# A change to a kernel

A Trainium2 kernel in Tile. Each change is traced through the code before it is run; then its result is given, and at the end why.

## The inputs

The reference program's inputs, by name, type and shape:

~~~text
L0_attn_x: float32 [4, 512, 1024]
L0_attn_w_qkv: float32 [1536, 1024]
L0_attn_b_qkv: float32 [1536]
L0_attn_w_o: float32 [1024, 1024]
L0_attn_b_o: float32 [1024]
L0_ffn_gate_w: float32 [8, 1024]
L0_ffn_base_w: float32 [1024, 1024]
L0_ffn_base_b: float32 [1024]
L0_ffn_lora_A: float32 [8, 16, 1024]
L0_ffn_lora_B: float32 [8, 1024, 16]
~~~

## The kernel

This version passes the check below.

~~~python
import heapq
import math
from contextlib import ExitStack
from functools import partial
import concourse.bass as bass
import concourse.tile as tile
from concourse import mybir
from concourse.masks import make_causal_mask, make_identity
from concourse._compat import with_exitstack
F32 = mybir.dt.float32
AF = mybir.ActivationFunctionType
ALU = mybir.AluOpType
AX = mybir.AxisListType
P = 128
HEADS, KV_HEADS, HD = 32, 8, 32
GROUP = HEADS // KV_HEADS
E, R = 8, 16
LORA_SCALE = 2.0
EPS = 1e-5
MASKED = -1e30
QUADS = P // HD
SIGNAL = 0.1
FILL = 0.3
TILING = 0.4
PAIRED = 0.55
SAFE = 0.6
class Task:
    def __init__(self, at=None):
        self.at, self.then = at, []
    def finish(self, at):
        self.at = at
        then, self.then = self.then, []
        for f in then:
            f()
class Slots:
    def __init__(self, n):
        self.free, self.queue = [0.0] * n, []
    def take(self):
        task = Task()
        if self.free and not self.queue:
            task.finish(heapq.heappop(self.free))
        else:
            self.queue.append(task)
        return task
    def give(self, at):
        if self.queue:
            self.queue.pop(0).finish(at)
        else:
            heapq.heappush(self.free, at)
class Op:
    def __init__(self, urgent, **on):
        self.urgent, self.on = urgent, on
        self.ready = self.seq = self.resume = None
class Step:
    def __init__(self, us, issue, needs=(), bank=False, soon=()):
        self.us, self.issue, self.needs = us, issue, list(needs) + list(soon)
        self.tiled = False
        self.bank, self.soon = bank, soon
        self.done = Task()
class Order:
    ENGINES = ("dve", "act", "pool", "sp")
    def __init__(self, banks):
        self.now = self.at = 0.0
        self.free = dict.fromkeys(self.ENGINES, 0.0)
        self.waiting = {e: [] for e in self.ENGINES}
        self.seq = 0
        self.banks = banks
    def start(self, chain, at=0.0):
        task = Task()
        self._go_on(chain, task, at)
        return task
    def _go_on(self, chain, task, at):
        outer, self.at = self.at, at
        self._goes_on(chain, task, at)
        self.at = outer
    def _goes_on(self, chain, task, at):
        what = next(chain, None)
        if what is None:
            task.finish(at)
        elif isinstance(what, Op):
            self.seq += 1
            what.ready, what.seq = at, self.seq
            what.resume = partial(self._go_on, chain, task)
            for e in what.on:
                self.waiting[e].append(what)
        elif isinstance(what, float):
            self._go_on(chain, task, at + what)
        else:
            tasks = [what] if isinstance(what, Task) else what
            left = [t for t in tasks if t.at is None]
            if not left:
                self._go_on(chain, task, max([at] + [t.at for t in tasks]))
                return
            count = [len(left)]
            def one_more():
                count[0] -= 1
                if not count[0]:
                    self._go_on(chain, task, max([at] + [t.at for t in tasks]))
            for t in left:
                t.then.append(one_more)
    def _next(self):
        best = None
        for e in self.ENGINES:
            ops = self.waiting[e]
            if not ops:
                continue
            start = max(self.free[e], min(op.ready for op in ops))
            op = min(
                (op for op in ops if op.ready <= start + 1e-9), key=lambda op: (op.urgent, op.seq)
            )
            us = op.on[e][0]
            sooner = [
                o for o in ops if o.urgent < op.urgent and o.ready < start + us / 2
            ]
            if sooner:
                op = min(sooner, key=lambda o: (o.ready, o.seq))
                start = max(self.free[e], op.ready)
            if best is None or start < best[0]:
                best = (start, e, op)
        return best
    def run(self, until):
        while True:
            what = self._next()
            if what is None or what[0] > until:
                return
            start, e, op = what
            for other in op.on:
                self.waiting[other].remove(op)
            us, issue = op.on[e]
            issue()
            self.free[e] = start + us
            op.resume(start + us + SIGNAL)
    def _ready(self, step):
        at = 0.0
        for t in step.needs:
            if t.at is None:
                return None
            at = max(at, t.at)
        if step.bank:
            if not self.banks.free:
                return None
            at = max(at, self.banks.free[0])
        return at
    def _take(self, step):
        if step.bank:
            heapq.heappop(self.banks.free)
        step.issue()
    def _choice(self, scores, values, lanes):
        later, ready = [], []
        score = scores[0] if scores else None
        pairs = (
            score is not None
            and values
            and values[0].tiled
            and all(t.at is not None for t in score.needs if t not in score.soon)
        )
        for lane in lanes:
            at = self._ready(lane[0])
            if at is None:
                continue
            later.append(at)
            if at <= self.now:
                if lane is values and pairs:
                    ready.append(lane)
                elif at + SAFE <= self.now:
                    return lane, None
                else:
                    ready.insert(0 if not ready or ready[0] is values else len(ready), lane)
        if ready:
            return ready[0], None
        what = self._next()
        if what is not None:
            later.append(max(what[0], self.now + 1e-6))
        if not later:
            raise RuntimeError("TensorE's work cannot go on")
        return None, min(later)
    def tensor(self, scores, urgent, values, dense):
        while True:
            self.run(self.now)
            dense = [lane for lane in dense if lane]
            lanes = [lane for lane in [scores, *urgent, values] if lane]
            lanes += sorted(dense, key=lambda lane: lane[0].bank)
            if not lanes:
                break
            lane, at = self._choice(scores, values, lanes)
            if lane is None:
                self.now = at
                continue
            steps = [lane.pop(0)]
            us = steps[0].us + TILING * steps[0].tiled
            if lane is scores and values and values[0].tiled:
                at = self._ready(values[0])
                if at is not None and at <= self.now:
                    steps.append(values.pop(0))
                    us = steps[0].us + steps[1].us + PAIRED
            for step in steps:
                self._take(step)
            self.now += us
            for step in steps:
                step.done.finish(self.now + FILL)
        self.run(float("inf"))
@with_exitstack
def kernel_body(
    ctx: ExitStack,
    tc: tile.TileContext,
    x: bass.AP,
    w_qkv: bass.AP,
    b_qkv: bass.AP,
    w_o: bass.AP,
    b_o: bass.AP,
    w_gl: bass.AP,
    w_base: bass.AP,
    b_base: bass.AP,
    w_lora: bass.AP,
    rope: bass.AP,
    out: bass.AP,
):
    nc = tc.nc
    NT, D = x.shape
    S = rope.shape[0]
    NQ = S // P
    ND = D // P
    NH = D // 512
    T = NT // P
    QKV = w_qkv.shape[1]
    KVD = KV_HEADS * HD
    NKT = KVD // P
    GL = E + E * R
    PSUM = bass.MemoryType.PSUM
    QSCALE = 1.0 / math.sqrt(HD)
    BANKS, SOFT = 4, 8
    const = ctx.enter_context(tc.tile_pool(name="const", bufs=1))
    xpool = ctx.enter_context(tc.tile_pool(name="xpool", bufs=1))
    acts = ctx.enter_context(tc.tile_pool(name="acts", bufs=3))
    ropes = ctx.enter_context(tc.tile_pool(name="ropes", bufs=1))
    qpool = ctx.enter_context(tc.tile_pool(name="qpool", bufs=3))
    kvpool = ctx.enter_context(tc.tile_pool(name="kvpool", bufs=3))
    soft = ctx.enter_context(tc.tile_pool(name="soft", bufs=SOFT))
    small = ctx.enter_context(tc.tile_pool(name="small", bufs=2))
    ps_sc = ctx.enter_context(tc.tile_pool(name="ps_sc", bufs=1, space=PSUM))
    ps = ctx.enter_context(tc.tile_pool(name="ps", bufs=BANKS, space=PSUM))
    ctx.enter_context(tc.manual_schedule())
    banks = Slots(BANKS)
    soft_slots, act_slots = Slots(SOFT), Slots(3)
    qT_slots, kT_slots, raw_slots, turn_slots = Slots(3), Slots(3), Slots(2), Slots(1)
    xa_slots, y_slots, w_slots = Slots(1), Slots(1), Slots(2)
    order = Order(banks)
    start = order.start
    def dve(us, urgent, issue):
        return Op(urgent, dve=(us, issue))
    def act(us, urgent, issue):
        return Op(urgent, act=(us, issue))
    def pool(us, urgent, issue):
        return Op(urgent, pool=(us, issue))
    def sp(us, issue):
        return Op(0, sp=(us, issue))
    def copy(n, out, in_):
        return Op(
            0,
            act=(0.15 + n * 0.00085, lambda: nc.scalar.copy(out(), in_())),
            dve=(0.15 + n * 0.00105, lambda: nc.vector.tensor_copy(out(), in_())),
        )
    ident = const.tile([P, P], F32, name="ident")
    make_identity(nc, ident)
    cmask = const.tile([P, P], F32, name="cmask")
    make_causal_mask(nc, cmask, MASKED)
    earlier = const.tile([P, E, E], F32, name="earlier")
    nc.gpsimd.memset(earlier, 1.0)
    nc.gpsimd.affine_select(
        out=earlier,
        in_=earlier,
        compare_op=ALU.is_gt,
        fill=0.0,
        base=0,
        pattern=[[1, E], [-1, E]],
        channel_multiplier=0,
    )
    neg_half = const.tile([P, 1], F32, name="neg_half")
    nc.gpsimd.memset(neg_half, -0.5)
    wqkv_sb = const.tile([P, ND, QKV], F32, name="wqkv_sb")
    rope_sb = const.tile([P, NQ, 2, HD], F32, name="rope_sb")
    bqkv_sb = const.tile([P, QKV], F32, name="bqkv_sb")
    wo_sb = const.tile([P, ND, D], F32, name="wo_sb")
    bo_sb = const.tile([P, D], F32, name="bo_sb")
    wgl_sb = const.tile([P, ND, GL], F32, name="wgl_sb")
    wbase_sb = const.tile([P, ND, D], F32, name="wbase_sb")
    wlora_sb = const.tile([P, D], F32, name="wlora_sb")
    bbase_sb = const.tile([P, D], F32, name="bbase_sb")
    LANDS = 2.0
    RATE = 370.0
    loaded = {}
    def load(name, kb, out, in_):
        loaded[name] = Task()
        return name, kb, out, in_
    def chunks(name, w_sb, w, at, n):
        return [
            load(
                (name, at, c),
                P * n * 4 / 1024,
                w_sb[:, c, at : at + n],
                w[c * P : (c + 1) * P, at : at + n],
            )
            for c in range(ND)
        ]
    def loads(what):
        def lands(name):
            yield LANDS
            loaded[name].finish(order.at)
        for name, kb, out, in_ in what:
            yield sp(kb / RATE, lambda: nc.sync.dma_start(out=out, in_=in_))
            start(lands(name), order.at)
    class Norm:
        def __init__(self, name, urgent):
            self.name, self.urgent = name, urgent
            self.stats = None
        def half(self, src, h):
            if self.stats is None:
                self.stats = small.tile([P, NH, 6], F32, tag="stats", name=f"stats_{self.name}")
            cols = slice(h * 512, (h + 1) * 512)
            yield dve(
                0.69,
                self.urgent,
                lambda: nc.vector.bn_stats(out=self.stats[:, h, :], in_=src()[:, cols]),
            )
        def scale(self):
            name = self.name
            def aggr():
                self.mv = small.tile([P, 2], F32, tag="mv", name=f"mv_{name}")
                nc.vector.bn_aggr(out=self.mv, in_=self.stats)
            def eps():
                self.veps = small.tile([P, 1], F32, tag="veps", name=f"veps_{name}")
                nc.vector.tensor_scalar_add(self.veps, self.mv[:, 1:2], EPS)
            def root():
                self.rstd = small.tile([P, 1], F32, tag="rstd", name=f"rstd_{name}")
                nc.gpsimd.tensor_tensor(out=self.rstd, in0=self.veps, in1=neg_half, op=ALU.pow)
            yield dve(0.2, self.urgent, aggr)
            yield dve(0.15, self.urgent, eps)
            yield pool(0.6, 0, root)
        def apply(self, dst, src, h):
            cols = slice(h * 512, (h + 1) * 512)
            yield dve(
                0.7,
                self.urgent,
                lambda: nc.vector.tensor_scalar(
                    dst()[:, cols],
                    src()[:, cols],
                    self.mv[:, 0:1],
                    self.rstd,
                    ALU.subtract,
                    ALU.mult,
                ),
            )
    def add_half(y, z, h, urgent, either=False):
        cols = slice(h * 512, (h + 1) * 512)
        def issue(engine):
            engine.tensor_tensor(out=y()[:, cols], in0=y()[:, cols], in1=z()[:, cols], op=ALU.add)
        on = {"pool": (1.3, partial(issue, nc.gpsimd))}
        if either:
            on["dve"] = (0.7, partial(issue, nc.vector))
        yield Op(urgent, **on)
    def transposes(dst, src, halves, name, slot):
        steps, ready = [], []
        for h in range(NH):
            ready.append(Task())
            def issue(h=h):
                pt = ps.tile([P, 4, P], F32, tag="ps", name=f"pt_{name}_{h}")
                for c in range(4):
                    at = (4 * h + c) * P
                    nc.tensor.transpose(pt[:, c, :], src()[:, at : at + P], ident)
                def end():
                    yield step.done
                    yield copy(512, lambda: dst()[:, 4 * h : 4 * h + 4, :], lambda: pt)
                    banks.give(order.at)
                    ready[h].finish(order.at)
                step = steps_of[h]
                start(end(), order.now)
            steps.append(Step(0.44, issue, [halves[h], slot], bank=True))
        steps_of = list(steps)
        return steps, ready
    def project(lhsT, w_sb, at, n, name, needs, take, more=None):
        acc = []
        steps = []
        def issue(c):
            if not acc:
                acc.append(ps.tile([P, 512], F32, tag="ps", name=f"acc_{name}"))
            last = c == ND - (more is None)
            nc.tensor.matmul(
                acc[0][:, :n],
                lhsT=lhsT()[:, c, :] if c < ND else more[0](),
                rhs=w_sb[:, c, at : at + n] if c < ND else more[1][:, at : at + n],
                start=(c == 0),
                stop=last,
            )
            if last:
                start(take(acc[0], steps_of[c].done), order.now)
        for c in range(ND + (more is not None)):
            us = 0.858 if n == 512 else 0.24
            steps.append(Step(us, partial(issue, c), needs[c], bank=(c == 0)))
        steps_of = list(steps)
        return steps
    def rotated(acc, b_at, n, i, name, urgent, hold):
        nh, half = n // HD, HD // 2
        yield raw_slots.take()
        raw = ropes.tile([P, 512], F32, tag="raw", bufs=2, name=f"raw_{name}")
        yield dve(
            0.1 + n * 0.00115,
            0,
            lambda: nc.vector.tensor_add(raw[:, :n], acc[:, :n], bqkv_sb[:, b_at : b_at + n]),
        )
        banks.give(order.at)
        yield turn_slots.take()
        turn = ropes.tile([P, 512], F32, tag="turn", name=f"turn_{name}")
        raw3, turn3 = (a[:, :n].rearrange("p (h d) -> p h d", d=HD) for a in (raw, turn))
        for a, b in ((0, half), (half, 0)):
            sin = rope_sb[:, i, 1, a : a + half].unsqueeze(1).to_broadcast([P, nh, half])
            yield dve(
                0.1 + n * 0.00065,
                urgent,
                lambda: nc.vector.tensor_tensor(
                    out=turn3[:, :, a : a + half],
                    in0=raw3[:, :, b : b + half],
                    in1=sin,
                    op=ALU.mult,
                ),
            )
        cos = rope_sb[:, i, 0, :].unsqueeze(1).to_broadcast([P, nh, HD])
        yield pool(
            0.2 + n * 0.0021,
            1,
            lambda: nc.gpsimd.tensor_tensor(out=raw3, in0=raw3, in1=cos, op=ALU.mult),
        )
        yield dve(
            0.1 + n * 0.0012,
            urgent,
            lambda: nc.vector.tensor_add(raw[:, :n], raw[:, :n], turn[:, :n]),
        )
        turn_slots.give(order.at)
        hold.append(raw)
    class Sequence:
        def __init__(self, b):
            self.kT = [None] * NKT
            self.kT_taken = [kT_slots.take() for _ in range(NKT)]
            self.has_k, self.v, self.has_v = {}, {}, {}
            self.b = b
            self.left = [NQ * GROUP] * NKT
        def k_tile(self, kt):
            if self.kT[kt] is None:
                self.kT[kt] = kvpool.tile([P, S], F32, tag="kT", name=f"kT_{self.b}_{kt}")
            return self.kT[kt]
    class Tokens:
        def __init__(self, t):
            self.t, self.i = t, t % NQ
            self.qT, self.has_q = {}, [Task() for _ in range(NH)]
            self.has_y, self.h_half = Task(), [Task() for _ in range(NH)]
            self.aT, self.has_aT = None, [Task() for _ in range(ND)]
            self.aT_taken, self.o_done, self.q_done = Task(), Task(), Task()
            self.low_done, self.hT_taken = Task(), Task()
            self.q_left = [GROUP] * NH
            self.seq = None
    class Job:
        def __init__(self, tok, name, has_k=True, has_q=True):
            self.tok, self.name, self.has_k, self.has_q = tok, name, has_k, has_q
            self.issued, self.in_x = Task(), [Task() for _ in range(NH)]
            self.xn = self.xnT = self.after = None
    tokens = [Tokens(t) for t in range(T)]
    first = T - NQ
    line = tokens[:first] + tokens[first + 1 :] + [tokens[first]]
    jobs = [Job(tok, f"{tok.t}", has_q=tok.t != first) for tok in tokens]
    jobs.append(Job(tokens[first], f"{first}q", has_k=False))
    for n, tok in enumerate(line):
        tok.before = line[n - 1] if n else None
        tok.last = n == T - 1
    def load_x(job):
        yield xa_slots.take()
        if job is not jobs[0]:
            yield has_wk
        rows = slice(job.tok.t * P, (job.tok.t + 1) * P)
        job.xn = xpool.tile([P, D], F32, tag="xa", name=f"xa_{job.name}")
        def lands(h):
            yield LANDS
            job.in_x[h].finish(order.at)
        for h in range(NH):
            cols = slice(h * 512, (h + 1) * 512)
            yield sp(
                P * 512 * 4 / 1024 / RATE,
                lambda: nc.sync.dma_start(out=job.xn[:, cols], in_=x[rows, cols]),
            )
            start(lands(h), order.at)
        job.issued.finish(order.at)
    def load_y(tok):
        last = tok.last
        yield (xa_slots if last else y_slots).take()
        yield has_wqkv
        def issue():
            tag = "xa" if last else "y"
            tok.y = xpool.tile([P, D], F32, tag=tag, name=f"y_{tok.t}")
            nc.sync.dma_start(out=tok.y, in_=x[tok.t * P : (tok.t + 1) * P, :])
        yield sp(P * D * 4 / 1024 / RATE, issue)
        yield LANDS
        tok.has_y.finish(order.at)
    def qkv(job, has_k, has_q):
        tok = job.tok
        t, i, seq = tok.t, tok.i, tok.seq
        norm = Norm(f"1_{job.name}", 3)
        halves = [Task() for _ in range(NH)]
        def normed():
            for h in range(NH):
                yield job.in_x[h]
                yield from norm.half(lambda: job.xn, h)
            yield from norm.scale()
            for h in range(NH):
                yield from norm.apply(lambda: job.xn, lambda: job.xn, h)
                halves[h].finish(order.at)
        start(normed())
        def xnT():
            if job.xnT is None:
                job.xnT = acts.tile([P, ND, P], F32, tag="actT", name=f"T_xn_{job.name}")
            return job.xnT
        taken = Task()
        def take_slot():
            if job.after is not None:
                yield job.after.aT_taken
            yield act_slots.take()
            taken.finish(order.at)
        start(take_slot())
        turns, ready = transposes(xnT, lambda: job.xn, halves, f"xn_{job.name}", taken)
        def free_x():
            yield [s.done for s in turns]
            xa_slots.give(order.at)
            if job is jobs[-1]:
                start(load_y(line[-1]), order.at)
        start(free_x())
        def take_kv(acc, done):
            yield done
            if not has_q:
                act_slots.give(order.at)
            has_v = seq.has_v[i]
            def v_issue():
                seq.v[i] = kvpool.tile([P, KVD], F32, tag="v", bufs=6, name=f"v_{t}")
                nc.vector.tensor_add(
                    seq.v[i], acc[:, KVD : 2 * KVD], bqkv_sb[:, D + KVD : D + 2 * KVD]
                )
            yield dve(0.41, 0, v_issue)
            has_v.finish(order.at)
            yield from rotated(acc, D, KVD, i, f"k_{t}", 2, raw_k)
            k_ready.finish(order.at)
        def turn_k():
            pt = ps.tile([P, 4, P], F32, tag="ps", name=f"pt_k_{t}")
            for kt in range(NKT):
                nc.tensor.transpose(pt[:, kt, :], raw_k[0][:, kt * P : (kt + 1) * P], ident)
            def end():
                yield step_k.done
                raw_slots.give(order.at)
                for kt in range(NKT):
                    yield copy(
                        P,
                        lambda: seq.k_tile(kt)[:, i * P : (i + 1) * P],
                        lambda: pt[:, kt, :],
                    )
                banks.give(order.at)
                seq.has_k[i].finish(order.at)
            start(end(), order.now)
        raw_k, k_ready = [], Task()
        step_k = Step(0.23, turn_k, [k_ready] + seq.kT_taken, bank=True)
        raw_q, q_ready = [[] for _ in range(NH)], [Task() for _ in range(NH)]
        def take_q(h, acc, done):
            yield done
            if h == NH - 1:
                act_slots.give(order.at)
            yield from rotated(acc, h * 512, 512, i, f"q_{t}_{h}", 2, raw_q[h])
            yield qT_slots.take()
            q_ready[h].finish(order.at)
        def turn_q(h):
            pt = ps.tile([P, 4, P], F32, tag="ps", name=f"pt_q_{t}_{h}")
            for c in range(4):
                nc.tensor.transpose(pt[:, c, :], raw_q[h][0][:, c * P : (c + 1) * P], ident)
            def end():
                yield steps_q[h].done
                raw_slots.give(order.at)
                tok.qT[h] = qpool.tile([P, 4, P], F32, tag="qT", name=f"qT_{t}_{h}")
                yield act(
                    0.6, 0, lambda: nc.scalar.activation(tok.qT[h], pt, AF.Copy, scale=QSCALE)
                )
                banks.give(order.at)
                tok.has_q[h].finish(order.at)
            start(end(), order.now)
        steps_q = [Step(0.44, partial(turn_q, h), [q_ready[h]], bank=True) for h in range(NH)]
        def needs(at, n):
            return [
                [ready[c // 4]] + ([loaded["qkv", at, c]] if not t else []) for c in range(ND)
            ]
        def take_aT():
            yield tok.has_q
            yield act_slots.take()
            tok.aT_taken.finish(order.at)
        products, turned = [], []
        if has_k:
            products += project(
                xnT, wqkv_sb, D, 2 * KVD, f"kv_{t}", needs(D, 2 * KVD), take_kv
            )
            turned.append(step_k)
        if has_q:
            for h in range(NH):
                products += project(
                    xnT,
                    wqkv_sb,
                    h * 512,
                    512,
                    f"q_{t}_{h}",
                    needs(h * 512, 512),
                    partial(take_q, h),
                )
            turned += steps_q
            start(take_aT())
        return turns, products, turned
    def attention_out(tok):
        t = tok.t
        norms = Norm(f"2_{t}", 2), Norm(f"3_{t}", 2)
        halves = [Task() for _ in range(NH)]
        summed = [Task() for _ in range(NH)]
        slot = Task()
        def w():
            if not hasattr(tok, "w"):
                tok.w = xpool.tile([P, D], F32, tag="wide", bufs=2, name=f"w_{t}")
            return tok.w
        def take_slot():
            if tok.before is not None:
                yield tok.before.o_done
            yield w_slots.take()
            slot.finish(order.at)
        start(take_slot())
        def take(h, acc, done):
            yield done
            if h == NH - 1:
                act_slots.give(order.at)
                tok.o_done.finish(order.at)
            cols = slice(h * 512, (h + 1) * 512)
            yield dve(0.69, 0, lambda: nc.vector.tensor_add(w()[:, cols], acc, bo_sb[:, cols]))
            banks.give(order.at)
            yield from norms[0].half(w, h)
            halves[h].finish(order.at)
        def sum_half(h):
            yield from norms[0].apply(w, w, h)
            yield from add_half(lambda: tok.y, w, h, 1, tok.last)
            yield from norms[1].half(lambda: tok.y, h)
            summed[h].finish(order.at)
        def rest():
            yield halves
            yield tok.has_y
            yield from norms[0].scale()
            for h in range(NH):
                start(sum_half(h), order.at)
            yield summed
            yield from norms[1].scale()
            for h in range(NH):
                yield from norms[1].apply(w, lambda: tok.y, h)
                tok.h_half[h].finish(order.at)
        start(rest())
        first = [loaded["o", 0, c] for c in range(ND)]
        steps = []
        for h in range(NH):
            needs = [
                ([tok.has_aT[ND - 2], slot] if not c else [tok.has_aT[c]])
                + ([first[c]] if not t else [])
                for c in range(ND)
            ]
            steps += project(
                lambda: tok.aT, wo_sb, h * 512, 512, f"o_{t}_{h}", needs, partial(take, h)
            )
        return steps
    def gate(t, logits_ps, w):
        lg = small.tile([P, E], F32, tag="lg", name=f"lg_{t}")
        yield dve(0.16, 2, lambda: nc.vector.tensor_copy(lg, logits_ps))
        nmax = small.tile([P, 1], F32, tag="gmax", name=f"gmax_{t}")
        yield dve(0.16, 2, lambda: nc.vector.tensor_reduce(nmax, lg, AX.X, ALU.max, negate=True))
        own = lg.unsqueeze(2).to_broadcast([P, E, E])
        other = lg.unsqueeze(1).to_broadcast([P, E, E])
        ex = small.tile([P, E], F32, tag="ex", name=f"ex_{t}")
        def exps():
            yield act(0.3, 1, lambda: nc.scalar.activation(ex, lg, AF.Exp, bias=nmax))
        has_ex = start(exps(), order.at)
        above = small.tile([P, E, E], F32, tag="above", bufs=1, name=f"above_{t}")
        tied = small.tile([P, E, E], F32, tag="tied", bufs=1, name=f"tied_{t}")
        rank = small.tile([P, E], F32, tag="rank", name=f"rank_{t}")
        for us, issue in (
            (0.3, lambda: nc.vector.tensor_tensor(out=above, in0=other, in1=own, op=ALU.is_gt)),
            (0.3, lambda: nc.vector.tensor_tensor(out=tied, in0=other, in1=own, op=ALU.is_equal)),
            (0.3, lambda: nc.vector.tensor_tensor(out=tied, in0=tied, in1=earlier, op=ALU.mult)),
            (0.3, lambda: nc.vector.tensor_tensor(out=above, in0=above, in1=tied, op=ALU.add)),
            (0.22, lambda: nc.vector.tensor_reduce(rank, above, AX.X, ALU.add)),
        ):
            yield dve(us, 2, issue)
        yield has_ex
        total = small.tile([P, 1], F32, tag="gtot", name=f"gtot_{t}")
        yield dve(
            0.25,
            2,
            lambda: nc.vector.scalar_tensor_tensor(
                w, rank, 2.0, ex, ALU.is_lt, ALU.mult, accum_out=total
            ),
        )
        yield dve(0.16, 2, lambda: nc.vector.reciprocal(total, total))
        yield dve(
            0.23,
            2,
            lambda: nc.vector.tensor_scalar(w, w, total, LORA_SCALE, ALU.mult, ALU.mult),
        )
    def ffn(tok):
        t = tok.t
        def hT():
            if not hasattr(tok, "hT"):
                tok.hT = acts.tile([P, ND, P], F32, tag="actT", name=f"T_h_{t}")
            return tok.hT
        taken = Task()
        def take_slot():
            yield tok.h_half[0]
            yield act_slots.take()
            taken.finish(order.at)
            tok.hT_taken.finish(order.at)
        start(take_slot())
        turns, ready = transposes(hT, lambda: tok.w, tok.h_half, f"h_{t}", taken)
        low_in = Task()
        def take_gl(gl, done):
            yield done
            w = small.tile([P, E], F32, tag="w", name=f"w_{t}")
            yield from gate(t, gl[:, :E], w)
            tok.low = small.tile([P, E, R], F32, tag="low", bufs=1, name=f"low_{t}")
            yield dve(
                0.29,
                2,
                lambda: nc.vector.tensor_tensor(
                    out=tok.low,
                    in0=gl[:, E:GL].rearrange("p (e r) -> p e r", r=R),
                    in1=w.unsqueeze(2).to_broadcast([P, E, R]),
                    op=ALU.mult,
                ),
            )
            banks.give(order.at)
            low_in.finish(order.at)
        def turn_low():
            pt = ps.tile([P, 4, P], F32, tag="ps", name=f"pt_low_{t}")
            nc.tensor.transpose(pt[:, 0, :], tok.low.rearrange("p e r -> p (e r)"), ident)
            def end():
                yield step_low.done
                tok.lowT = small.tile([P, P], F32, tag="lowT", bufs=1, name=f"lowT_{t}")
                yield copy(P, lambda: tok.lowT, lambda: pt[:, 0, :])
                banks.give(order.at)
                tok.low_done.finish(order.at)
            start(end(), order.now)
        step_low = Step(0.11, turn_low, [low_in], bank=True)
        norm = Norm(f"4_{t}", 3)
        halves = [Task() for _ in range(NH)]
        added, out_halves = [Task() for _ in range(NH)], [Task() for _ in range(NH)]
        def take(n, acc, done):
            yield done
            cols = slice(n * 512, (n + 1) * 512)
            yield dve(
                0.69, 0, lambda: nc.vector.tensor_add(tok.w[:, cols], acc, bbase_sb[:, cols])
            )
            banks.give(order.at)
            yield from norm.half(lambda: tok.w, n)
            halves[n].finish(order.at)
        def out_half(h):
            yield from norm.apply(lambda: tok.w, lambda: tok.w, h)
            yield from add_half(lambda: tok.y, lambda: tok.w, h, 2, tok.last)
            added[h].finish(order.at)
            cols = slice(h * 512, (h + 1) * 512)
            yield sp(
                0.7,
                lambda: nc.sync.dma_start(
                    out=out[t * P : (t + 1) * P, cols], in_=tok.y[:, cols]
                ),
            )
            yield LANDS
            out_halves[h].finish(order.at)
        def rest():
            yield halves
            act_slots.give(order.at)
            yield from norm.scale()
            for h in range(NH):
                start(out_half(h), order.at)
            yield added
            w_slots.give(order.at)
            yield out_halves
            if not tok.last:
                y_slots.give(order.at)
        start(rest())
        def needs(name, at, more=()):
            return [
                [ready[c // 4]] + ([loaded[name, at, c]] if not t else []) for c in range(ND)
            ] + list(more)
        gl = project(
            hT,
            wgl_sb,
            0,
            GL,
            f"gl_{t}",
            [[r, loaded["gl"]] if not t else [r] for r in (ready[c // 4] for c in range(ND))],
            take_gl,
        )
        f = [
            project(
                hT,
                wbase_sb,
                n * 512,
                512,
                f"f_{t}_{n}",
                needs("base", 0, [[tok.low_done] + ([loaded["lora"]] if not t else [])]),
                partial(take, n),
                more=(lambda: tok.lowT, wlora_sb),
            )
            for n in range(NH)
        ]
        return turns, gl + f[0][:ND] + f[1][:2] + f[0][ND:] + f[1][2:], [step_low]
    class Group:
        def __init__(self, tok, at, n):
            self.tok, self.seq, self.at, self.n = tok, tok.seq, at, n
            self.kt = at // GROUP
            self.name = f"{tok.t}_{at}"
            self.parts = 2 if self.tok in line[-2:] else 1
            self.exps, self.normed = [Task() for _ in range(QUADS)], [Task() for _ in range(QUADS)]
            self.pr, self.prT = [None] * QUADS, [None] * QUADS
            self.has_prT = [Task() for _ in range(QUADS)]
    def scores(g):
        tok, seq = g.tok, g.seq
        i, n = tok.i, (tok.i + 1) * P
        sc = ps_sc.tile([P, QUADS, 512], F32, tag="sc", name=f"sc_{g.name}")
        for c in range(g.n):
            for r in range(QUADS):
                rows = slice(r * HD, (r + 1) * HD)
                nc.tensor.matmul(
                    sc[:, r, c * n : (c + 1) * n],
                    lhsT=tok.qT[g.kt][rows, (g.at + c) % GROUP, :],
                    rhs=seq.kT[g.kt][rows, :n],
                    start=True,
                    stop=True,
                )
        sc4 = sc[:, :, : g.n * n].rearrange("p r (c k) -> p r c k", c=g.n)
        nmax = small.tile([P, QUADS, GROUP], F32, tag="nmax", name=f"nmax_{g.name}")
        total = small.tile([P, QUADS, GROUP], F32, tag="total", name=f"total_{g.name}")
        rtot = small.tile([P, QUADS, GROUP], F32, tag="rtot", name=f"rtot_{g.name}")
        def quadrant(r):
            yield soft_slots.take()
            pr = soft.tile([P, GROUP, P], F32, tag="soft", name=f"pr_{g.name}_{r}")
            pr = g.pr[r] = pr.rearrange("p a b -> p (a b)")
            for c in range(g.n):
                yield act(
                    0.42 + n * 0.00092,
                    1,
                    lambda: nc.scalar.activation(
                        pr[:, c * n : (c + 1) * n],
                        sc4[:, r, c, :],
                        AF.Exp,
                        bias=nmax[:, r, c : c + 1],
                        accum_out=total[:, r, c : c + 1],
                    ),
                )
            g.exps[r].finish(order.at)
            yield dve(0.17, 1, lambda: nc.vector.reciprocal(rtot[:, r, : g.n], total[:, r, : g.n]))
            for c in range(g.n):
                yield pool(
                    0.3 + n * 0.00085,
                    1,
                    lambda: nc.gpsimd.tensor_scalar(
                        pr[:, c * n : (c + 1) * n],
                        pr[:, c * n : (c + 1) * n],
                        rtot[:, r, c : c + 1],
                        1.0,
                        ALU.mult,
                        ALU.mult,
                    ),
                )
            g.normed[r].finish(order.at)
        def softmax():
            yield g.scored.done
            tok.q_left[g.kt] -= g.n
            if not tok.q_left[g.kt]:
                qT_slots.give(order.at)
            seq.left[g.kt] -= g.n
            if not seq.left[g.kt]:
                kT_slots.give(order.at)
            q = QUADS // g.parts
            for r0 in range(0, QUADS, q):
                some = slice(r0, r0 + q)
                diag = sc4[:, some, :, i * P : n]
                yield dve(
                    0.15 + q * g.n * 0.135,
                    1,
                    lambda: nc.vector.tensor_tensor(
                        out=diag,
                        in0=diag,
                        in1=cmask.unsqueeze(1).unsqueeze(1).to_broadcast([P, q, g.n, P]),
                        op=ALU.add,
                    ),
                )
                yield dve(
                    0.15 + q * g.n * n * 0.00105,
                    1,
                    lambda: nc.vector.tensor_reduce(
                        nmax[:, some, : g.n], sc4[:, some], AX.X, ALU.max, negate=True
                    ),
                )
                for r in range(r0, r0 + q):
                    start(quadrant(r), order.at)
        start(softmax(), order.now)
    def turn(g, r):
        m = g.n * (g.tok.i + 1)
        pt = ps.tile([P, 4, P], F32, tag="ps", name=f"pt_p_{g.name}_{r}")
        for j in range(m):
            nc.tensor.transpose(pt[:, j, :], g.pr[r][:, j * P : (j + 1) * P], ident)
        def end():
            yield g.turned[r].done
            soft_slots.give(order.at)
            yield soft_slots.take()
            prT = g.prT[r] = soft.tile([P, NQ, P], F32, tag="soft", name=f"prT_{g.name}_{r}")
            yield copy(m * P, lambda: prT[:, :m, :], lambda: pt[:, :m, :])
            banks.give(order.at)
            g.has_prT[r].finish(order.at)
        start(end(), order.now)
    def values(g):
        tok, i = g.tok, g.tok.i
        if tok.aT is None:
            tok.aT = acts.tile([P, ND, P], F32, tag="actT", name=f"aT_{tok.t}")
        av = ps.tile([P, GROUP, P], F32, tag="ps", name=f"av_{g.name}")
        for c in range(g.n):
            for j in range(i + 1):
                for r in range(QUADS):
                    head = g.kt * GROUP + r
                    nc.tensor.matmul(
                        av[r * HD : (r + 1) * HD, c, :],
                        lhsT=g.seq.v[j][:, head * HD : (head + 1) * HD],
                        rhs=g.prT[r][:, c * (i + 1) + j, :],
                        start=(j == 0),
                        stop=(j == i),
                    )
        def end():
            yield g.valued.done
            for r in range(QUADS):
                soft_slots.give(order.at)
            yield copy(
                g.n * P, lambda: tok.aT[:, g.at : g.at + g.n, :], lambda: av[:, : g.n, :]
            )
            banks.give(order.at)
            for c in range(g.n):
                tok.has_aT[g.at + c].finish(order.at)
        start(end(), order.now)
    has_wk, has_wqkv = Task(), Task()
    def all_loads():
        q = chunks("qkv", wqkv_sb, w_qkv, 0, D)
        rotate = [
            load("rope", 128, rope_sb, rope.rearrange("(i p) a d -> p i a d", p=P)),
            load("bqkv", 768, bqkv_sb, b_qkv.broadcast_to([P, QKV])),
        ]
        early = chunks("qkv", wqkv_sb, w_qkv, D, 2 * KVD) + q[:2] + rotate + q[2:4]
        then = q[4:]
        for c in range(ND):
            loaded["qkv", 512, c] = loaded["qkv", 0, c]
        late = (
            chunks("o", wo_sb, w_o, 0, D)
            + [
                load("bo", 512, bo_sb, b_o.broadcast_to([P, D])),
                load("gl", 544, wgl_sb, w_gl.rearrange("(c p) e -> p c e", p=P)),
            ]
            + chunks("base", wbase_sb, w_base, 0, D)
            + [
                load("lora", 512, wlora_sb, w_lora),
                load("bbase", 512, bbase_sb, b_base.broadcast_to([P, D])),
            ]
        )
        def chain():
            yield jobs[0].issued
            yield from loads(early)
            has_wk.finish(order.at)
            yield jobs[1].issued
            yield from loads(then)
            has_wqkv.finish(order.at)
            yield from loads(late)
        start(chain())
    all_loads()
    sequences = [Sequence(b) for b in range(T // NQ)]
    for tok in tokens:
        tok.seq = sequences[tok.t // NQ]
        tok.seq.has_k[tok.i], tok.seq.has_v[tok.i] = Task(), Task()
    for n, job in enumerate(jobs):
        at = line.index(job.tok) if job.has_q else n
        job.after = line[at - 1] if at > 2 else line[0] if at == 2 else None
        start(load_x(job))
    for tok in line[:-1]:
        start(load_y(tok))
    score_lane, value_lane, turn_lanes, dense_lanes = [], [], [], []
    groups = []
    for tok in line:
        n = min(GROUP, NQ // (tok.i + 1))
        groups += [Group(tok, at, n) for at in range(0, ND, n)]
    *groups, g0, g1 = groups
    groups.insert(len(groups) - 1, g1)
    groups.insert(len(groups) - 3, g0)
    for k, g in enumerate(groups):
        tok = g.tok
        blocks = g.n * (tok.i + 1)
        needs = [tok.has_q[g.kt]] + [tok.seq.has_k[i] for i in range(tok.i + 1)]
        soon = groups[k - 1].exps if k else []
        if k > 1:
            needs += [s.done for s in groups[k - 2].turned]
        g.scored = Step(0.218 * blocks, partial(scores, g), needs, soon=soon)
        g.turned = [
            Step(0.109 * blocks, partial(turn, g, r), [g.normed[r]], bank=True)
            for r in range(QUADS)
        ]
        needs = g.has_prT + [tok.seq.has_v[i] for i in range(tok.i + 1)] + [tok.aT_taken]
        g.valued = Step(0.218 * blocks, partial(values, g), needs, bank=True)
        g.scored.tiled = g.valued.tiled = True
        score_lane.append(g.scored)
        value_lane += g.turned + [g.valued]
    left = list(jobs)
    for n in range(T + 2):
        if n > 1:
            dense_lanes.append(attention_out(line[n - 2]))
        while n < T and left and (left[0].tok.t <= line[n].t or n == T - 1):
            job = left.pop(0)
            turns, dense, turns_after = qkv(job, job.has_k, job.has_q)
            turn_lanes += [turns, turns_after]
            dense_lanes.append(dense)
        if n > 1:
            turns, dense, turn_low = ffn(line[n - 2])
            turn_lanes += [turns, turn_low]
            dense_lanes.append(dense)
    order.tensor(score_lane, turn_lanes, value_lane, dense_lanes)
def _arrays(inputs):
    import numpy as np
    a = {k: np.asarray(v) for k, v in inputs.items()}
    x = a["L0_attn_x"]
    b, s, d = x.shape
    half = HD // 2
    paired = np.concatenate([np.arange(half) * 2, np.arange(half) * 2 + 1])
    per = P // HD
    heads = np.array(
        [
            (kt * per + r) * GROUP + j
            for kt in range(KV_HEADS // per)
            for j in range(GROUP)
            for r in range(per)
        ]
    )
    q_cols = (heads[:, None] * HD + paired[None, :]).ravel()
    k_cols = d + (np.arange(KV_HEADS)[:, None] * HD + paired[None, :]).ravel()
    v_cols = d + KV_HEADS * HD + np.arange(KV_HEADS * HD)
    order = np.concatenate([q_cols, k_cols, v_cols])
    o_rows = (heads[:, None] * HD + np.arange(HD)[None, :]).ravel()
    one = np.float32(1.0)
    freq = one / np.float32(10000.0) ** (np.arange(0, HD, 2, dtype=np.float32) / np.float32(HD))
    angle = np.arange(s, dtype=np.float32)[:, None] * freq[None, :].astype(np.float32)
    cos, sin = np.cos(angle), np.sin(angle)
    rope = np.stack(
        [np.concatenate([cos, cos], 1), np.concatenate([-sin, sin], 1)], axis=1
    ).astype(np.float32)
    e, r, _ = a["L0_ffn_lora_A"].shape
    lora_a = a["L0_ffn_lora_A"].reshape(e * r, d)
    laid = {
        "x": x.reshape(b * s, d),
        "w_qkv": a["L0_attn_w_qkv"].T[:, order],
        "b_qkv": a["L0_attn_b_qkv"][order][None, :],
        "w_o": a["L0_attn_w_o"].T[o_rows, :],
        "b_o": a["L0_attn_b_o"][None, :],
        "w_gl": np.concatenate([a["L0_ffn_gate_w"], lora_a], axis=0).T,
        "w_base": a["L0_ffn_base_w"].T,
        "b_base": a["L0_ffn_base_b"][None, :],
        "w_lora": a["L0_ffn_lora_B"].transpose(0, 2, 1).reshape(e * r, d),
        "rope": rope,
    }
    return {k: np.ascontiguousarray(v) for k, v in laid.items()}, (b, s, d)
def kernel(**inputs):
    import concourse.bacc as _bacc
    import concourse.tile as _tile
    from concourse.bass_utils import run_bass_kernel_spmd as _run
    laid, shape = _arrays(inputs)
    nc = _bacc.Bacc("TRN2", target_bir_lowering=False, num_devices=1)
    arrays, args = {}, []
    for name, a in laid.items():
        arrays[f"in_{name}_dram"] = a
        args.append(
            nc.dram_tensor(
                f"in_{name}_dram", a.shape, mybir.dt.from_np(a.dtype), kind="ExternalInput"
            ).ap()
        )
    args.append(
        nc.dram_tensor(
            "out_0_dram", (shape[0] * shape[1], shape[2]), F32, kind="ExternalOutput"
        ).ap()
    )
    with _tile.TileContext(nc) as tc:
        kernel_body(tc, *args)
    r = _run(nc, [arrays], core_ids=[0])
    return r.results[0]["out_0_dram"].reshape(shape)
~~~

## The check

Each version is built for the chip and then run in the instruction-level simulator with its race detector on. The run must end, and the outputs must be finite and agree with the reference within bounds. A version can fail by a data race, a semaphore race, a deadlock, NaN or inf, wrong values, a read of memory that it has not written, or a refusal by the build. The simulator fills memory that was never written with NaN and refuses most reads of bytes that still belong to an earlier tile. Tile gives a tile its slot at its first write; tiles of one tag take their slots in the order in which the code first writes them, while other ready work may be reordered; a deadlock over slots is found when the kernel is built.

## Change 1, to the kernel above

~~~diff
--- before.py
+++ after.py
@@ -145,29 +145,35 @@
         if step.bank:
             heapq.heappop(self.banks.free)
         step.issue()
+    def _is_ready(self, step):
+        at = self._ready(step)
+        return at is not None and at <= self.now
+    def _comes(self, step):
+        return all(t.at is not None for t in step.needs if t not in step.soon)
     def _choice(self, scores, values, lanes):
-        later, ready = [], []
+        later, ready, last = [], [], []
         score = scores[0] if scores else None
-        pairs = (
-            score is not None
-            and values
-            and values[0].tiled
-            and all(t.at is not None for t in score.needs if t not in score.soon)
-        )
+        value = values[0] if values and values[0].tiled else None
+        waiting = []
+        if score is not None and value is not None:
+            if self._comes(score):
+                waiting.append(values)
+            if self._comes(value) and not self._is_ready(value):
+                waiting.append(scores)
         for lane in lanes:
             at = self._ready(lane[0])
             if at is None:
                 continue
             later.append(at)
             if at <= self.now:
-                if lane is values and pairs:
-                    ready.append(lane)
+                if any(lane is w for w in waiting):
+                    last.append(lane)
                 elif at + SAFE <= self.now:
                     return lane, None
                 else:
-                    ready.insert(0 if not ready or ready[0] is values else len(ready), lane)
-        if ready:
-            return ready[0], None
+                    ready.append(lane)
+        if ready or last:
+            return (ready + last)[0], None
         what = self._next()
         if what is not None:
             later.append(max(what[0], self.now + 1e-6))
@@ -188,11 +194,9 @@
                 continue
             steps = [lane.pop(0)]
             us = steps[0].us + TILING * steps[0].tiled
-            if lane is scores and values and values[0].tiled:
-                at = self._ready(values[0])
-                if at is not None and at <= self.now:
-                    steps.append(values.pop(0))
-                    us = steps[0].us + steps[1].us + PAIRED
+            if lane is scores and values and values[0].tiled and self._is_ready(values[0]):
+                steps.append(values.pop(0))
+                us = steps[0].us + steps[1].us + PAIRED
             for step in steps:
                 self._take(step)
             self.now += us
@@ -1007,8 +1011,8 @@
             Step(0.109 * blocks, partial(turn, g, r), [g.normed[r]], bank=True)
             for r in range(QUADS)
         ]
-        needs = g.has_prT + [tok.seq.has_v[i] for i in range(tok.i + 1)] + [tok.aT_taken]
-        g.valued = Step(0.218 * blocks, partial(values, g), needs, bank=True)
+        needs = [tok.seq.has_v[i] for i in range(tok.i + 1)] + [tok.aT_taken]
+        g.valued = Step(0.218 * blocks, partial(values, g), needs, bank=True, soon=g.has_prT)
         g.scored.tiled = g.valued.tiled = True
         score_lane.append(g.scored)
         value_lane += g.turned + [g.valued]
~~~

### Trace

1. The diff, hunk by hunk.
- Hunk 1: adds `_is_ready` and `_comes` and rewrites `_choice`. A lane in `waiting` goes to `last`; `scores` can now be deferred too. It alters only the trace order of TensorE steps, and through it the order of first writes in tags such as "ps" (4 banks), "sc" (1 slot), "soft" (8), "actT" (3), "qT" (3), "kT" (3), "v" (6), "raw" (2), "wide" (2), and the one-slot tags of `small`.
- Hunk 2: the pairing test in `tensor` is rewritten with `_is_ready(values[0])`.
- Hunk 3: `g.has_prT` moves from `needs` to `soon=` in `g.valued`. It touches the reads of `g.prT[r]` (tag "soft") and `av` (tag "ps").
- No engine instruction, shape or pool size is added or removed.

2. Hunk 2. The old code computed `at = self._ready(values[0])` and tested `at is not None and at <= self.now`. `_is_ready` has the same two lines. The scores step has `bank=False`, so popping it first takes no bank from `banks.free`; `_take` on the value step pops a bank that `_ready` has just seen. The behaviour is identical.

3. Hunk 3. Can `values(g)` be traced before `g.prT[r]` exists? `Step.__init__` sets `self.needs = list(needs) + list(soon)`, so `has_prT` remains in `needs`. `_ready` loops `for t in step.needs` and returns None while any `t.at is None`. `has_prT[r]` finishes after `yield copy(m * P, ...)` has issued the write of `prT[:, :m, :]`. `values` reads `g.prT[r][:, c * (i + 1) + j, :]`, at most index `g.n*(i+1)-1 = m-1`. With NQ = 4: i=0, n=4, m=4; i=1, n=2, m=4; i=2, n=1, m=3; i=3, n=1, m=4. All reads fall inside the written part. Only `_comes` ignores the `soon` tasks.

4. Can `_choice` stall or raise? A deferred lane that is ready lands in `last`, and `if ready or last: return (ready + last)[0], None` returns it whenever nothing else is ready. Both `scores` and `values` can be in `waiting`, but `scores` is added only when `not self._is_ready(value)`, so `values` is then not ready and does not reach `last`. The `RuntimeError` needs `later` empty, which is reached under the same conditions as before: no lane with a known time and no pending Op. Deferral lasts only while dense or turn lanes have ready steps, and those lanes are finite.

5. When does scores deferral apply? `values[0].tiled` holds only when the head of `value_lane` is a `g.valued`, so all four `g.turned` of group k have been issued. Scores of group k+1 or k+2 wait behind dense work until the prT copies of group k end, then pair. Scores k+2 needs `groups[k].turned` done and `groups[k+1].exps`. These needs are unchanged, so the single "sc" slot is allocated again only after every `AF.Exp` reading `sc4` of the earlier group has been issued. The mask add and `tensor_reduce` on `sc4` come before those exps in `softmax`.

6. Data races under a new order. Tile records dependencies from the tile access history of the traced order and emits the semaphores. A valid trace order is what matters: each read is traced after its write. The row-tiled matmuls in `scores` write `sc[:, r, ...]`, one 2 KiB bank per r, which meets the rule in the Trainium skill page "PSUM — Partial Sum Buffer" that different row tiles may not write one bank together. In `values`, the four column tiles write separate quadrants of `av`, each with `start=(j == 0)`. Earlier c columns are complete before the next `start`, which clears bits, not data. None of this depends on the lane order.

7. Do the modelled tags stay within their slots under a new order? Counting "soft": group k holds 4 pr; `turn.end` gives one and takes one for prT, so 4 stay held until `values.end` gives 4 back. Group k+1 holds 4 pr. Scores k+2 needs `turned` of k done, and its quadrants queue on `soft_slots.take()`. Can those queued quadrants take the slot that turn k gives back and starve prT of k? `step.done.finish` runs `end()`, which gives and takes at once, before scores k+2 can be chosen. For turn k+1: `value_lane` puts `valued` k ahead of `turned` k+1, so 4 slots return first and go to the queued k+2 quadrants; the queue is then empty when k+1 gives and retakes. If scores k+2 is deferred, it issues alone from `last`, paired with valued k or after it, with the same count of 8.

8. Banks. `banks.free` is popped in `_take` and pushed after the evacuating copy is issued. A `turn` bank is held until the prT copy, which step 7 shows gets its slot. A deferred scores step holds no "ps" bank. With 4 banks held by dense accumulators, `values` is not ready and scores stay in `last`; each accumulator's later steps are in its own lane and have `bank=False`. One possible hold: `take_q` keeps the bank until `raw_slots.take()`, and raw frees only after `turn_q`, which needs a bank and a `qT` slot, which frees after scores. Scores still issue from `last` once nothing else is ready, so that chain unwinds. More dense work running ahead makes this state likelier, and `turn_q` needing a bank while 4 are held is not excluded by a printed line.

9. Tags with no model slots, among others: "v" (bufs=6), "stats", "mv", "rstd", "nmax", "total", "rtot" (bufs=2), "low", "lowT". Can dense work run further ahead now? "v": a sequence needs 4 tiles; xnT of a job waits `job.after.aT_taken` (line[at-1]), so v of token t is written at most about two tokens ahead of the attending token. At a sequence boundary 4+2 = 6 fits. At the last sequence, the tokens follow `line` with the same gate, except that the kv-only job of token 12 shares token 13's gate, `line[11]`. "nmax/total/rtot": group k+2 reuses k's slot after `turned` k, which needs `normed` k. "stats": norms 1, 2, 3, 4 share 2 slots; a third `bn_stats` tile opened on DVE before an earlier `bn_aggr` would wait on a release traced later. Norm 1 (next job), norm 2 and norm 4 (earlier tokens) are timed by the model, and `w_slots`, `y_slots`, `xa_slots` limit overlap but do not strictly cap it at two. The shift in timing could open three at once; the printed lines neither force nor exclude it.

10. Weighing. No read loses its need, no operand changes, and the modelled slots close in steps 5 and 7. The remaining risk is order-dependent: three live "stats" tiles in two slots, or a bank cycle as in step 8, either giving a deadlock at build. Neither is certain. The riskiest changed access is the read of `g.prT[r]` in `values`, closed by `list(needs) + list(soon)`. The forecast is a pass, with deadlock the likeliest alternative.

Verdict before the run: it passes the check (chance of passing: 80 in 100).

### Result

The version deadlocked.

~~~text
DeadlockException: Deadlock detected!
Tile stats_2_5_3694 (needed by I-3708, InstBNStats from kernel.py::327) is waiting for a slot of tag 'stats' of pool 'small' (bufs=2); all of that tag's slots are held by stats_1_8_3623, stats_3_4_3687.
Tile pt_p_6_1_3_3768 (needed by I-3769, InstMatmult from kernel.py::914) is waiting for a slot of tag 'ps' of pool 'ps' (bufs=4); all of that tag's slots are held by acc_o_5_1_3689, pt_p_6_1_0_3741, pt_p_6_1_1_3747, pt_p_6_1_2_3756.
If the tiles on a line above must be live at the same time, raise bufs= for their tag or give some of them another tag.
  line 1095, in kernel: with _tile.TileContext(nc) as tc:
~~~

## Trying a fix

Step 9 found it: `stats_2_5` is the third, while `stats_1_8` and `stats_3_4` hold both slots. The "ps" line likely follows from it. One `xa` and two `wide` slots cap live norms at three, so `stats`, `mv`, `veps` and `rstd` each need three slots.

~~~diff
--- before.py
+++ after.py
@@ -320,5 +320,7 @@
         def half(self, src, h):
             if self.stats is None:
-                self.stats = small.tile([P, NH, 6], F32, tag="stats", name=f"stats_{self.name}")
+                self.stats = small.tile(
+                    [P, NH, 6], F32, tag="stats", bufs=3, name=f"stats_{self.name}"
+                )
             cols = slice(h * 512, (h + 1) * 512)
             yield dve(
@@ -330,11 +332,11 @@
             name = self.name
             def aggr():
-                self.mv = small.tile([P, 2], F32, tag="mv", name=f"mv_{name}")
+                self.mv = small.tile([P, 2], F32, tag="mv", bufs=3, name=f"mv_{name}")
                 nc.vector.bn_aggr(out=self.mv, in_=self.stats)
             def eps():
-                self.veps = small.tile([P, 1], F32, tag="veps", name=f"veps_{name}")
+                self.veps = small.tile([P, 1], F32, tag="veps", bufs=3, name=f"veps_{name}")
                 nc.vector.tensor_scalar_add(self.veps, self.mv[:, 1:2], EPS)
             def root():
-                self.rstd = small.tile([P, 1], F32, tag="rstd", name=f"rstd_{name}")
+                self.rstd = small.tile([P, 1], F32, tag="rstd", bufs=3, name=f"rstd_{name}")
                 nc.gpsimd.tensor_tensor(out=self.rstd, in0=self.veps, in1=neg_half, op=ALU.pow)
             yield dve(0.2, self.urgent, aggr)
~~~

Norm 1 lives under the one `xa` slot; norms 2, 3 and 4 of a token follow one another under one of two `wide` slots, so three slots cover every order. The additions take 64 + 3 * 32 = 160 bytes per partition, and the tiles total about 212,064 of about 212,800 before them. The remaining risk is a second fault in a one-slot tag such as `low` or `lowT`, which the first deadlock hid. A pass is likely. Chance of passing: 85 in 100.

The patched version passed the check.

The run passed, so the "ps" line needed no patch of its own. The patch cures the "stats" fault and keeps the whole change, for 160 bytes per partition. The added slots of `mv`, `veps` and `rstd` were not tested alone, so their need is unproven. The last token is exempt from `y_slots`, which leaves `low` and `lowT` with one uncounted slot each. The patched version was not run on a chip.

## Why change 1 failed

Tiles that must be live together need as many slots in their tag; the message states this rule. `bn_stats` and the releasing `bn_aggr` both run on VectorE, and under `tc.manual_schedule()` each engine issues its instructions in the order written, so a stalled write also blocks a release behind it. No `Slots` object counts the tag. Before the change, only the modelled timing protected these lines.

On a chip. The build stops while the instructions are being ordered, so no program exists and nothing reaches a chip.

The trace in hindsight. Step 9 reached the place and left it open: "The shift in timing could open three at once; the printed lines neither force nor exclude it." Step 10 named it among the remaining risks and still forecast a pass.

The `take_slot` of `attention_out` waits only for `tok.before.o_done` and a `w` slot, so the next projection may overlap the earlier token's norms. The first norm has urgency 3, the lowest, so it can keep its slot while others open. Whether the collision occurs could be settled only by running the timing model.

Step 9 named "norm 2 and norm 4"; the message shows norms 2 and 3 beside norm 1. Step 1 omitted the two-slot tags of `small`. The bank cycle of step 8 through `take_q` is not what the message names, and the patched version keeps four banks and passes. Step 10 also gave that cycle the wrong outcome: `Slots` counts the banks, so a cycle with no ready lane and no pending `Op` would raise the `RuntimeError` of `_choice`, before Tile could report a deadlock.

To carry over. When a change alters the issue order of a hand-written scheduler, list every pool tag that the scheduler does not count, and compare its `bufs` with the largest number of live tiles that the counted slots allow. Where that number exceeds `bufs` and a release can be ordered behind the stalled write, on its own engine or through other engines, weigh a deadlock as a serious outcome.
